# A change to a kernel

A Trainium2 kernel in Tile for eight cores. Each change is traced through the code before it is run; then its result is given, and at the end why.

## The inputs

From the reference program:

~~~python
kernel_name = 'mk_seq_preln_d1_jaxref_r8_a2981b'
_drawn_inputs = setup_float32
def setup_float32(seed: int=0):
    np.random.seed(seed)
    _w = jnp.asarray
    def _L0_attn_setup():
        import jax, jax.numpy as jnp
        import numpy as np
        D_K, D_MODEL, NUM_HEADS = (64, 128, 16)
        def _xavier(key, shape):
            fan_in, fan_out = (shape[-2], shape[-1])
            limit = float(np.sqrt(6.0 / (fan_in + fan_out)))
            return jax.random.uniform(key, shape, jnp.float32, -limit, limit)
        key = jax.random.key(0)
        kx, kq, kk, kv, ko = jax.random.split(key, 5)
        x = jax.random.normal(kx, (2, 256, D_MODEL), dtype=jnp.float32)
        w_q = _xavier(kq, (NUM_HEADS, D_MODEL, D_K))
        w_k = _xavier(kk, (NUM_HEADS, D_MODEL, D_K))
        w_v = _xavier(kv, (NUM_HEADS, D_MODEL, D_K))
        w_o = _xavier(ko, (NUM_HEADS * D_K, D_MODEL))
        return {'x': x, 'w_q': w_q, 'w_k': w_k, 'w_v': w_v, 'w_o': w_o}
    _L0_attn_in = _L0_attn_setup()
    def _L0_ffn_setup():
        import math
        import jax, jax.numpy as jnp
        import numpy as np
        B, S, D, F, E = (8, 256, 128, 512, 8)
        CAPACITY_FACTOR = 1.0
        key = jax.random.key(0)
        k1, k2, k3, k4 = jax.random.split(key, 4)
        x = jax.random.normal(k1, (B, S, D), dtype=jnp.float32)
        Wr = jax.random.normal(k2, (D, E), dtype=jnp.float32) * (1.0 / math.sqrt(D))
        W1 = jax.random.normal(k3, (E, D, F), dtype=jnp.float32) * (1.0 / math.sqrt(D))
        W2 = jax.random.normal(k4, (E, F, D), dtype=jnp.float32) * (1.0 / math.sqrt(F))
        return {'x': x, 'Wr': Wr, 'W1': W1, 'W2': W2}
    _L0_ffn_in = _L0_ffn_setup()
    _d = {'L0_attn_x': _L0_attn_in['x'], 'L0_attn_w_q': _L0_attn_in['w_q'], 'L0_attn_w_k': _L0_attn_in['w_k'], 'L0_attn_w_v': _L0_attn_in['w_v'], 'L0_attn_w_o': _L0_attn_in['w_o'], 'L0_ffn_Wr': _L0_ffn_in['Wr'], 'L0_ffn_W1': _L0_ffn_in['W1'], 'L0_ffn_W2': _L0_ffn_in['W2']}
    _x0 = _d['L0_attn_x']
    _d['L0_attn_x'] = jax.random.normal(jax.random.fold_in(jax.random.key(0), 1), (4, 1024, 128), dtype=_x0.dtype)
    del _x0
    return _d
def setup_float32(seed=0):
    import zlib
    import numpy as np
    out = dict(_drawn_inputs(seed))
    spreads = {}
    factors = {}
    for name, (base, spread) in spreads.items():
        noise = np.random.default_rng([zlib.crc32(name.encode()), seed]).standard_normal(out[name].shape)
        drawn = base * np.exp(spread * noise) if base else spread * noise
        out[name] = jnp.asarray(drawn.astype(out[name].dtype))
    for name, factor in factors.items():
        out[name] = (out[name] * factor).astype(out[name].dtype)
    return out
def setup_inputs():
    return {k: jnp.asarray(v).astype(jnp.bfloat16) for k, v in setup_float32(0).items()}
~~~

## The kernel

This version passes the check below.

~~~python
import numpy as np
import concourse.bass as bass
import concourse.tile as tile
from concourse import mybir
from concourse.libnrt import (
    PhysicalAddress,
    get_dma_mask_from_physical,
    logical_to_physical_core_id,
)
F32 = mybir.dt.float32
BF16 = mybir.dt.bfloat16
U32 = mybir.dt.uint32
ACTF = mybir.ActivationFunctionType
ALU = mybir.AluOpType
AX = mybir.AxisListType
POOL = mybir.EngineType.Pool
CHIP = [list(range(8))]
E_N = 8
CAP = 512.0
EPS = 1e-5
def input_shard_spec():
    return {"L0_attn_x": (("core_a", "core_b"), None, None)}
def route(arm, target_rank):
    rank = arm.logical % 8
    lg = arm.logical - rank + target_rank
    pd = logical_to_physical_core_id(lg, arm.node_id_4, trn_type="TRN2")
    pa = PhysicalAddress.from_phys(pd)
    mask = get_dma_mask_from_physical(arm.pa.phys, pd)
    return pa, mask
def popcount(x):
    return bin(x).count("1")
def kernel(tc, ins, outs):
    nc = tc.nc
    x_in = ins["L0_attn_x"]
    wq_in, wk_in, wv_in = ins["L0_attn_w_q"], ins["L0_attn_w_k"], ins["L0_attn_w_v"]
    wo_in = ins["L0_attn_w_o"]
    wr_in, w1_in, w2_in = ins["L0_ffn_Wr"], ins["L0_ffn_W1"], ins["L0_ffn_W2"]
    out = outs[0]
    with (
        tc.sbuf_pool(name="const", bufs=1) as cp,
        tc.sbuf_pool(name="work", bufs=2) as wp,
        tc.psum_pool(name="psS", bufs=3) as psS,
        tc.psum_pool(name="psM", bufs=1) as psM,
    ):
        xt = cp.tile([128, 8, 128], BF16, name="xt")
        for hf, eng in ((0, nc.sync), (1, nc.scalar)):
            eng.dma_start(
                out=xt[:, 4 * hf:4 * hf + 4, :],
                in_=x_in[0, 512 * hf:512 * hf + 512, :].rearrange("(p j) d -> p j d", j=4),
            )
        nc.scalar.preload_act_table_set("natural_log_exp_and_others")
        spid = nc.sync.partition_id()
        spar = spid % 2
        wk = cp.tile([128, 8, 64], BF16, name="wk")
        wq = cp.tile([128, 8, 64], BF16, name="wq")
        wv = cp.tile([128, 8, 64], BF16, name="wv")
        for t, src in ((wk, wk_in), (wq, wq_in), (wv, wv_in)):
            nc.sync.dma_start(out=t[:], in_=src[bass.ds(spar * 8, 8), :, :].rearrange("h d k -> d h k"))
        wo = cp.tile([128, 4, 128], BF16, name="wo")
        nc.sync.dma_start(out=wo[:], in_=wo_in[bass.ds(spar * 512, 512), :].rearrange("(g p) d -> p g d", p=128))
        tri = nc.inline_tensor(np.tril(np.ones((8, 8), np.float32), -1).copy(), name="tri8")
        prevm = cp.tile([1, 8], F32, name="prevm")
        nc.sync.dma_start(out=prevm[:], in_=tri[bass.ds(spid, 1), :])
        wr = cp.tile([128, 8], BF16, name="wr")
        nc.sync.dma_start(out=wr[:], in_=wr_in[:, :])
        w1 = cp.tile([128, E_N, 512], BF16, name="w1")
        w2 = cp.tile([128, E_N, 4, 128], BF16, name="w2")
        for g in range(2):
            es = slice(4 * g, 4 * g + 4)
            nc.sync.dma_start(out=w1[:, es], in_=w1_in[es, :, :].rearrange("e d f -> d e f"))
            nc.sync.dma_start(out=w2[:, es], in_=w2_in[es, :, :].rearrange("e (p t) d -> p e t d", t=4))
        w1v = w1[:].rearrange("d e (p t) -> d e t p", t=4)
        ppar = nc.gpsimd.partition_id() % 2
        ident = cp.tile([128, 128], BF16, name="ident")
        nc.gpsimd.memset(ident[:], 1.0)
        nc.gpsimd.affine_select(
            out=ident[:], in_=ident[:], compare_op=ALU.is_equal, fill=0.0, base=0,
            pattern=[[-1, 128]], channel_multiplier=1,
        )
        vaug = [cp.tile([128, 8, 2, 65], BF16, name=f"vaug{i}") for i in range(4)]
        for v in vaug:
            nc.gpsimd.memset(v[:, :, :, 64:65], 1.0)
        lst = cp.tile([128, 128], BF16, name="lst")
        nc.gpsimd.memset(lst[:], 1.0)
        nc.gpsimd.affine_select(
            out=lst[:], in_=lst[:], compare_op=ALU.is_gt, fill=0.0, base=0,
            pattern=[[1, 128]], channel_multiplier=-1,
        )
        iota8 = cp.tile([128, 8], F32, name="iota8")
        nc.gpsimd.iota(iota8[:], pattern=[[1, 8]], base=0, channel_multiplier=0, allow_small_or_imprecise_dtypes=True)
        epst = cp.tile([128, 1], F32, name="epst")
        nc.vector.memset(epst[:], EPS)
        ones_row = cp.tile([1, 128], F32, name="ones_row")
        nc.vector.memset(ones_row[:], 1.0)
        ones_col = cp.tile([128, 1], BF16, name="ones_col")
        nc.vector.memset(ones_col[:], 1.0)
        psend = cp.tile([128, 4, 128], BF16, name="psend")
        precv = cp.tile([128, 4, 128], BF16, name="precv")
        cnt_send = cp.tile([1, 8], F32, name="cnt_send")
        cnt_recv = cp.tile([1, 8, 8], F32, name="cnt_recv")
        osend = cp.tile([128, 4, 128], BF16, name="osend")
        orecv = cp.tile([128, 8, 4, 128], BF16, name="orecv")
        nc.gpsimd.memset(orecv[:], 0.0)
        mbank = psM.tile([128, 4, 256], F32, name="mbank")
        mctr = [0]
        def mslot(shape, dt, name):
            k = mctr[0] % 4
            mctr[0] += 1
            ap = mbank[:, k, :]
            if dt == BF16:
                ap = ap.bitcast(BF16)
            n = int(np.prod(shape[1:]))
            ap = ap[:shape[0], :n]
            if len(shape) == 3:
                ap = ap.rearrange("p (a b) -> p a b", a=shape[1])
            return ap
        xn = cp.tile([128, 8, 128], BF16, name="xn")
        xnT = [cp.tile([128, 512], BF16, name=f"xnT{i}") for i in range(2)]
        base = [cp.tile([128, 2, 128], F32, name=f"base{j}") for j in range(4)]
        for hf in range(2):
            st = wp.tile([128, 4, 6], F32, name="st")
            mv = wp.tile([128, 4, 2], F32, name="mv")
            for j in range(4):
                nc.vector.bn_stats(st[:, j, :], xt[:, 4 * hf + j, :])
            for j in range(4):
                nc.vector.bn_aggr(mv[:, j, :], st[:, j, :])
            lnv = wp.tile([128, 4], F32, name="lnv")
            rstd = wp.tile([128, 4], F32, name="rstd")
            nb = wp.tile([128, 4], F32, name="nb")
            nc.scalar.activation(lnv[:], mv[:, :, 1], ACTF.Ln, bias=epst[:])
            nc.scalar.activation(rstd[:], lnv[:], ACTF.Exp, scale=-0.5)
            nc.vector.scalar_tensor_tensor(nb[:], mv[:, :, 0], -1.0, rstd[:], op0=ALU.mult, op1=ALU.mult)
            for j in range(4):
                b = 4 * hf + j
                if j < 2:
                    nc.vector.tensor_scalar(
                        xn[:, b, :], xt[:, b, :], mv[:, j, 0:1], rstd[:, j:j + 1],
                        op0=ALU.subtract, op1=ALU.mult,
                    )
                else:
                    nc.scalar.activation(
                        xn[:, b, :], xt[:, b, :], ACTF.Identity, bias=nb[:, j:j + 1], scale=rstd[:, j:j + 1]
                    )
            tp = mslot([128, 4, 128], BF16, "tp")
            for j in range(4):
                nc.tensor.transpose(tp[:, j, :], xn[:, 4 * hf + j, :], ident[:])
            nc.vector.tensor_copy(xnT[hf][:].rearrange("d (j p) -> d j p", j=4), tp)
        for j in range(4):
            for hf in range(2):
                nc.gpsimd.tensor_tensor(base[j][:, hf], xt[:, 4 * hf + j], xn[:, 4 * hf + j], op=ALU.add)
        KT = [[cp.tile([128, 512], BF16, name=f"KT{i}_{c}") for c in range(2)] for i in range(4)]
        QT = [cp.tile([128, 2, 512], BF16, name=f"QT{i}") for i in range(4)]
        QL = [cp.tile([128, 2, 128], BF16, name=f"QL{i}") for i in range(4)]
        def hpw(w, hp):
            return w[:, 2 * hp:2 * hp + 2, :].rearrange("d h k -> d (h k)")
        def evac(eng, dst, src):
            if eng == "act":
                nc.scalar.copy(dst, src)
            else:
                nc.vector.tensor_copy(dst, src)
        def proj_kq(w, hp, dst, hf, q, eng="dve"):
            ps = mslot([128, 256], F32, "pj")
            nc.tensor.matmul(ps, lhsT=hpw(w, hp), rhs=xnT[hf][:, 256 * q:256 * q + 256], start=True, stop=True)
            evac(eng, dst[:, 256 * q:256 * q + 256], ps)
        def proj_v(hp, b, eng="dve"):
            ps = mslot([128, 2, 128], F32, "pv")
            for j in range(2):
                bb = b + j
                nc.tensor.matmul(
                    ps[:, j, :], lhsT=xnT[bb // 4][:, 128 * (bb % 4):128 * (bb % 4) + 128], rhs=hpw(wv, hp),
                    start=True, stop=True,
                )
            evac(eng, vaug[hp][:, b:b + 2, :, 0:64], ps.rearrange("p j (h k) -> p j h k", h=2))
        def last_q(hp):
            nc.gpsimd.tensor_copy(QL[hp][:, 0, :], QT[hp][:, bass.ds(ppar, 1), 384:512].rearrange("p o c -> p (o c)"))
            nc.gpsimd.tensor_copy(QL[hp][:, 1, :], QT[hp][:, bass.ds(1 - ppar, 1), 384:512].rearrange("p o c -> p (o c)"))
        def proj(hp):
            for hf in range(2):
                for q in range(2):
                    proj_kq(wk, hp, KT[hp][hf], hf, q)
                    yield 132
                for q in range(2):
                    proj_kq(wq, hp, QT[hp][:, hf], hf, q)
                    yield 132
            last_q(hp)
            for b in range(0, 8, 2):
                proj_v(hp, b)
                yield 132
        zb = [cp.tile([128, 512], BF16, name=f"zb{i}") for i in range(8)]
        rcs = cp.tile([128, 8, 8], F32, name="rcs")
        def qcols(hp, qb):
            if qb % 4 == 3:
                return QL[hp][:, qb // 4, :]
            return QT[hp][:, qb // 4, 128 * (qb % 4):128 * (qb % 4) + 128]
        def qk(hp, qb, kh):
            s = psS.tile([128, 2, 4, 128], F32, name="S", tag="S")
            q = qcols(hp, qb)
            for k in range(4):
                for i in range(2):
                    nc.tensor.matmul(
                        s[:, i, k, :], lhsT=KT[hp][kh][64 * i:64 * i + 64, 128 * k:128 * k + 128],
                        rhs=q[64 * i:64 * i + 64, :], start=True, stop=True,
                    )
            p = wp.tile([128, 2, 4, 128], BF16, name="P", tag="P", bufs=8)
            nc.scalar.activation(p[:], s[:], ACTF.Exp, scale=0.125)
            return p
        def pv(hp, qb, ps):
            o = mslot([128, 2, 65], F32, "O")
            for i in range(2):
                for kt in range(8):
                    nc.tensor.matmul(
                        o[:, i, :], lhsT=ps[kt // 4][:, i, kt % 4, :], rhs=vaug[hp][:, kt, i, :],
                        start=(kt == 0), stop=(kt == 7),
                    )
            rc = rcs[:, qb, 2 * hp:2 * hp + 2]
            nc.vector.reciprocal(rc, o[:, :, 64])
            nc.vector.tensor_tensor(
                zb[qb][:, 128 * hp:128 * hp + 128].rearrange("p (i k) -> p i k", i=2),
                o[:, :, 0:64], rc[:, :, None].to_broadcast([128, 2, 64]), op=ALU.mult,
            )
        part = [cp.tile([128, 2, 128], F32, name=f"part{j}") for j in range(3)]
        OH = cp.tile([128, 4, 8], BF16, name="OH")
        prob = cp.tile([128, 4], F32, name="prob")
        hres = cp.tile([128, 4, 128], F32, name="hres")
        hpre = cp.tile([128, 4, 128], F32, name="hpre")
        ysb = cp.tile([128, 4, 128], F32, name="ysb")
        def z_attn(qb, then=None):
            tp = mslot([128, 4, 128], BF16, "ztp")
            for g in range(4):
                nc.tensor.transpose(tp[:, g, :], zb[qb][:, 128 * g:128 * g + 128], ident[:])
            zT = wp.tile([128, 4, 128], BF16, name="zT")
            nc.vector.tensor_copy(zT[:], tp)
            yield 264
            yield None
            a = mslot([128, 128], F32, "attn")
            for g in range(4):
                nc.tensor.matmul(a, lhsT=zT[:, g, :], rhs=wo[:, g, :], start=(g == 0), stop=(g == 3))
            j, hf = qb % 4, qb // 4
            if j < 3:
                nc.vector.tensor_copy(part[j][:, hf, :], a)
            elif hf == 1:
                nc.vector.tensor_copy(psend[:, 3, :], a)
            else:
                nc.vector.tensor_tensor(hres[:, 3, :], a, hpre[:, 3, :], op=ALU.add)
            yield 264
            if then is not None:
                then()
        def moe(j, tail=False):
            if j < 3:
                nc.vector.tensor_tensor(hres[:, j, :], hpre[:, j, :], precv[:, j, :], op=ALU.add)
            h = hres[:, j, :]
            st = wp.tile([128, 6], F32, name="st2")
            mv = wp.tile([128, 2], F32, name="mv2")
            nc.vector.bn_stats(st[:], h)
            nc.vector.bn_aggr(mv[:], st[:])
            lnv = wp.tile([128, 1], F32, name="lnv2")
            rstd = wp.tile([128, 1], F32, name="rstd2")
            nc.scalar.activation(lnv[:], mv[:, 1:2], ACTF.Ln, bias=epst[:])
            nc.scalar.activation(rstd[:], lnv[:], ACTF.Exp, scale=-0.5)
            h2 = wp.tile([128, 128], BF16, name="h2")
            nc.vector.tensor_scalar(h2[:], h, mv[:, 0:1], rstd[:], op0=ALU.subtract, op1=ALU.mult)
            yield None
            yield None
            yield None
            tp = mslot([128, 128], BF16, "h2tp")
            nc.tensor.transpose(tp, h2[:], ident[:])
            h2T = wp.tile([128, 128], BF16, name="h2T")
            nc.vector.tensor_copy(h2T[:], tp)
            yield 66
            yield None
            lg = mslot([128, 8], F32, "lg")
            nc.tensor.matmul(lg, lhsT=h2T[:], rhs=wr[:], start=True, stop=True)
            lgs = wp.tile([128, 8], F32, name="lgs")
            nc.vector.tensor_copy(lgs[:], lg)
            mx = wp.tile([128, 8], F32, name="mx")
            nc.vector.max(mx[:], lgs[:])
            mi = wp.tile([128, 8], U32, name="mi")
            nc.vector.max_index(mi[:], mx[:], lgs[:])
            mif = wp.tile([128, 1], F32, name="mif")
            nc.vector.tensor_copy(mif[:], mi[:, 0:1])
            ohf = wp.tile([128, 8], F32, name="ohf")
            nc.vector.tensor_scalar(ohf[:], iota8[:], mif[:], None, op0=ALU.is_equal)
            nc.vector.tensor_copy(OH[:, j, :], ohf[:])
            nmx = wp.tile([128, 1], F32, name="nmx")
            nc.vector.tensor_scalar(nmx[:], mx[:, 0:1], -1.0, None, op0=ALU.mult)
            ex = wp.tile([128, 8], F32, name="ex")
            se = wp.tile([128, 1], F32, name="se")
            nc.scalar.activation(ex[:], lgs[:], ACTF.Exp, bias=nmx[:], accum_out=se[:])
            nc.vector.reciprocal(prob[:, j:j + 1], se[:])
            yield 30
            hs = {}
            def up(e):
                hs[e] = wp.tile([128, 4, 128], BF16, name="hs", tag="hs", bufs=5)
                for q in range(2):
                    ps = mslot([128, 2, 128], F32, "hT")
                    for t in range(2):
                        nc.tensor.matmul(ps[:, t, :], lhsT=w1v[:, e, 2 * q + t, :], rhs=h2T[:], start=True, stop=True)
                    dst = hs[e][:, 2 * q:2 * q + 2, :]
                    if tail and q == 1:
                        nc.scalar.activation(dst, ps, ACTF.Relu)
                    else:
                        nc.vector.tensor_scalar(dst, ps, 0.0, None, op0=ALU.max)
                    yield 132
            def down(e):
                y = mslot([128, 2, 128], F32, "y")
                for i in range(2):
                    for t in range(4):
                        nc.tensor.matmul(
                            y[:, i, :], lhsT=hs[e + i][:, t, :], rhs=w2[:, e + i, t, :],
                            start=(t == 0), stop=(t == 3),
                        )
                acc = ysb[:, j, :]
                for i in range(2):
                    if e + i == 0:
                        nc.vector.tensor_scalar(acc, y[:, 0, :], ohf[:, 0:1], None, op0=ALU.mult)
                    else:
                        nc.vector.scalar_tensor_tensor(
                            acc, y[:, i, :], ohf[:, e + i:e + i + 1], acc, op0=ALU.mult, op1=ALU.add
                        )
            for e in range(E_N):
                yield from up(e)
                if e % 2 == 0 and e >= 2:
                    down(e - 2)
                    yield 528
            down(6)
            yield 528
        bg = []
        def pump(budget):
            for it in bg:
                it[1] = False
            while budget > 0:
                live = [it for it in bg if not it[1]]
                if not live:
                    return
                for it in live:
                    if budget <= 0:
                        break
                    try:
                        c = next(it[0])
                        if c is None:
                            it[1] = True
                        else:
                            budget -= c
                    except StopIteration:
                        bg.remove(it)
        def drain(gen):
            for it in list(bg):
                if it[0] is gen:
                    for _ in gen:
                        pass
                    bg.remove(it)
        def add(gen):
            bg.append([gen, False])
            return gen
        PA = 4
        with tc.collective(
            replica_groups=CHIP,
            shared_outs=[precv[:], cnt_recv[:], orecv[:]],
            sems=PA + 2,
        ) as cc:
            s_cnt, s_out = cc.sems[PA], cc.sems[PA + 1]
            def send_pair(j):
                n = None
                for arm in tc.SwitchCoreId([POOL], n=256):
                    rank = arm.logical % 8
                    pa, mask = route(arm, rank ^ 1)
                    n = popcount(mask) if n is None else n
                    assert n == popcount(mask)
                    cc.remote_dma(
                        precv[:, j, :], psend[:, j, :], remote_sem=cc.sems[j],
                        pid=pa.pnc, routing_id=pa.rid, dma_engine_mask=mask,
                    )
                cc.wait_inc(cc.sems[j], n, acquire=[precv[:]])
            def pair_done(j):
                o = lambda t, r: t[:, bass.ds(r, 1), :].rearrange("p o d -> p (o d)")
                nc.gpsimd.tensor_copy(psend[:, j, :], o(part[j], 1 - ppar))
                nc.gpsimd.tensor_tensor(hpre[:, j, :], o(part[j], ppar), o(base[j], ppar), op=ALU.add)
                send_pair(j)
                add(moe(j))
            def last_pre():
                send_pair(3)
                nc.gpsimd.tensor_tensor(
                    hpre[:, 3, :], base[3][:, bass.ds(ppar, 1), :].rearrange("p o d -> p (o d)"), precv[:, 3, :],
                    op=ALU.add,
                )
            groups = []
            for hp in range(4):
                groups.append([(hp, 0, 0), (hp, 1, 0)])
                groups.append([(hp, 0, 1), (hp, 1, 1)])
                groups.append([(hp, 4, 0), (hp, 4, 1)])
            for qb in (5, 2, 6, 7, 3):
                for hp in range(4):
                    groups.append([(hp, qb, 0), (hp, qb, 1)])
            for q in range(2):
                proj_kq(wk, 0, KT[0][0], 0, q, "dve" if q == 0 else "act")
                proj_kq(wq, 0, QT[0][:, 0], 0, q, "dve" if q == 0 else "act")
            with tc.manual_schedule(engines={mybir.EngineType.PE}):
                P = {}
                pend = []
                gens = {}
                finished = {}
                def run_pv():
                    while pend:
                        hp, qb = pend.pop(0)
                        pv(hp, qb, (P.pop((hp, qb, 0)), P.pop((hp, qb, 1))))
                        finished[qb] = finished.get(qb, 0) + 1
                        if finished[qb] == 4:
                            then = None
                            if qb in (4, 5, 6):
                                then = (lambda j: (lambda: pair_done(j)))(qb - 4)
                            elif qb == 7:
                                then = last_pre
                            if qb != 3:
                                add(z_attn(qb, then))
                for gi, grp in enumerate(groups):
                    hp0 = grp[0][0]
                    if hp0 in gens:
                        drain(gens.pop(hp0))
                    if gi == 2:
                        pass
                    for u in grp:
                        P[u] = qk(*u)
                    if gi == 0:
                        for q in range(2):
                            proj_kq(wk, 0, KT[0][1], 1, q, "dve")
                        for b in range(0, 4, 2):
                            proj_v(0, b)
                    elif gi == 1:
                        for q in range(2):
                            proj_kq(wq, 0, QT[0][:, 1], 1, q, "dve")
                        last_q(0)
                        for b in range(4, 8, 2):
                            proj_v(0, b)
                    if gi % 3 == 1 and gi < 9:
                        hp = gi // 3 + 1
                        gens[hp] = add(proj(hp))
                    pump(200)
                    run_pv()
                    pump(500)
                    for u in grp:
                        if u[2] == 1:
                            pend.append((u[0], u[1]))
                run_pv()
            for _ in z_attn(3):
                pass
            add(moe(3, True))
            while bg:
                pump(10000)
            s4 = cp.tile([128, 8], BF16, name="s4")
            pj = cp.tile([128, 4, 8], BF16, name="pjx")
            sb = cp.tile([128, 4, 8], BF16, name="sbx")
            nc.vector.memset(pj[:, 0, :], 0.0)
            nc.vector.tensor_copy(pj[:, 1, :], OH[:, 0, :])
            nc.vector.tensor_tensor(pj[:, 2, :], pj[:, 1, :], OH[:, 1, :], op=ALU.add)
            nc.vector.tensor_tensor(pj[:, 3, :], pj[:, 2, :], OH[:, 2, :], op=ALU.add)
            nc.vector.tensor_tensor(s4[:], pj[:, 3, :], OH[:, 3, :], op=ALU.add)
            nc.vector.tensor_copy(sb[:], s4[:, None, :].to_broadcast([128, 4, 8]))
            cps = mslot([1, 8], F32, "cps")
            nc.tensor.matmul(cps, lhsT=ones_col[:], rhs=s4[:], start=True, stop=True)
            nc.vector.tensor_copy(cnt_send[:], cps)
            inc = cc.remote_dma_broadcast_einops(
                cnt_recv[:], cnt_send[:], remote_sem=s_cnt, repeat="R p f -> S p R f"
            )
            cc.wait_inc(s_cnt, inc, acquire=[cnt_recv[:]])
            off = cp.tile([1, 8], F32, name="off")
            cm = cp.tile([1, 8, 8], F32, name="cm")
            nc.vector.tensor_tensor(cm[:], cnt_recv[:], prevm[:, :, None].to_broadcast([1, 8, 8]), op=ALU.mult)
            nc.vector.tensor_reduce(off[:], cm[:].rearrange("o r e -> o e r"), axis=AX.X, op=ALU.add)
            off4 = cp.tile([1, 4, 8], F32, name="off4")
            nc.vector.tensor_copy(off4[:], off[:, None, :].to_broadcast([1, 4, 8]))
            rk = mslot([128, 4, 8], F32, "rk")
            rkf = rk.rearrange("p j e -> p (j e)")
            nc.tensor.matmul(rkf, lhsT=lst[:], rhs=sb[:].rearrange("p j e -> p (j e)"), start=True, stop=False)
            nc.tensor.matmul(rkf, lhsT=ident[:], rhs=pj[:].rearrange("p j e -> p (j e)"), start=False, stop=False)
            nc.tensor.matmul(rkf, lhsT=ones_row[:], rhs=off4[:].rearrange("p j e -> p (j e)"), start=False, stop=True)
            kp = cp.tile([128, 4, 8], F32, name="kp")
            nc.vector.scalar_tensor_tensor(kp[:], rk, CAP, OH[:], op0=ALU.is_lt, op1=ALU.mult)
            keep = cp.tile([128, 4], F32, name="keep")
            nc.vector.tensor_reduce(keep[:], kp[:], axis=AX.X, op=ALU.add)
            cf = cp.tile([128, 4], F32, name="cf")
            nc.vector.tensor_tensor(cf[:], keep[:], prob[:], op=ALU.mult)
            for j in range(4):
                nc.vector.scalar_tensor_tensor(
                    osend[:, j, :], ysb[:, j, :], cf[:, j:j + 1], hres[:, j, :], op0=ALU.mult, op1=ALU.add
                )
            for arm in tc.SwitchCoreId([POOL], n=256):
                rank = arm.logical % 8
                if rank == 0:
                    cnt = 0
                    for r in range(1, 8):
                        lg = arm.logical + r
                        ps_ = logical_to_physical_core_id(lg, arm.node_id_4, trn_type="TRN2")
                        cnt += popcount(get_dma_mask_from_physical(ps_, arm.pa.phys))
                    cc.wait_inc(s_out, cnt, acquire=[orecv[:]])
                else:
                    pa, mask = route(arm, 0)
                    cc.remote_dma(
                        orecv[:, rank], osend[:], remote_sem=s_out,
                        pid=pa.pnc, routing_id=pa.rid, dma_engine_mask=mask,
                    )
            ov = out[:, :, :].rearrange("b s d -> (b s) d").rearrange("(r p j) d -> p r j d", r=8, j=4)
            nc.sync.dma_start(out=ov[:, 0], in_=osend[:])
            nc.sync.dma_start(out=ov[:, 1:8], in_=orecv[:, 1:8])
~~~

## The check

Each version is built for the chip and then run in the instruction-level simulator with its race detector on. The run must end, and the outputs must be finite and agree with the reference within bounds. A version can fail by a data race, a semaphore race, a deadlock, NaN or inf, wrong values, a read of memory that it has not written, or a refusal by the build. The simulator fills memory that was never written with NaN and refuses most reads of bytes that still belong to an earlier tile. Tile gives a tile its slot at its first write; tiles of one tag take their slots in the order in which the code first writes them, while other ready work may be reordered; a deadlock over slots is found when the kernel is built. The race detector takes semaphore waits and drains, with what follows from them, as order. Queue order serves between TensorE's matmuls and transposes, except in the row-tile case below; on another engine it does not order a compute instruction's write after an earlier compute instruction's read, whatever the distance. It also counts as data races, when nothing orders them, two engines on one PSUM bank and 32-partition quadrant, reads included; two matmuls from different row tiles of one tiling mode into one bank and quadrant; and two Pool instructions in which different Q7 cores both read or both write the same 16 partitions, the cores being counted from each operand's start partition. A wait on an engine's compute instruction covers its earlier compute instructions. Most reads of SBUF or PSUM bytes last written under another tensor's name are refused, padding included.

## Change 1, to the kernel above

~~~diff
--- before.py
+++ after.py
@@ -16,6 +16,8 @@
 POOL = mybir.EngineType.Pool
 CHIP = [list(range(8))]
 E_N = 8
+S_BUFS, S_SPLIT, M_BUFS, GROUP = 2, False, 4, 1
+BUDGET = (100, 300)
 CAP = 512.0
 EPS = 1e-5
 def input_shard_spec():
@@ -39,8 +41,8 @@
     with (
         tc.sbuf_pool(name="const", bufs=1) as cp,
         tc.sbuf_pool(name="work", bufs=2) as wp,
-        tc.psum_pool(name="psS", bufs=3) as psS,
-        tc.psum_pool(name="psM", bufs=1) as psM,
+        tc.psum_pool(name="psS", bufs=S_BUFS) as psS,
+        tc.psum_pool(name="psM", bufs=M_BUFS) as psM,
     ):
         xt = cp.tile([128, 8, 128], BF16, name="xt")
         for hf, eng in ((0, nc.sync), (1, nc.scalar)):
@@ -101,19 +103,8 @@
         osend = cp.tile([128, 4, 128], BF16, name="osend")
         orecv = cp.tile([128, 8, 4, 128], BF16, name="orecv")
         nc.gpsimd.memset(orecv[:], 0.0)
-        mbank = psM.tile([128, 4, 256], F32, name="mbank")
-        mctr = [0]
         def mslot(shape, dt, name):
-            k = mctr[0] % 4
-            mctr[0] += 1
-            ap = mbank[:, k, :]
-            if dt == BF16:
-                ap = ap.bitcast(BF16)
-            n = int(np.prod(shape[1:]))
-            ap = ap[:shape[0], :n]
-            if len(shape) == 3:
-                ap = ap.rearrange("p (a b) -> p a b", a=shape[1])
-            return ap
+            return psM.tile(shape, dt, name=name, tag="M")[:]
         xn = cp.tile([128, 8, 128], BF16, name="xn")
         xnT = [cp.tile([128, 512], BF16, name=f"xnT{i}") for i in range(2)]
         base = [cp.tile([128, 2, 128], F32, name=f"base{j}") for j in range(4)]
@@ -193,16 +184,24 @@
                 return QL[hp][:, qb // 4, :]
             return QT[hp][:, qb // 4, 128 * (qb % 4):128 * (qb % 4) + 128]
         def qk(hp, qb, kh):
-            s = psS.tile([128, 2, 4, 128], F32, name="S", tag="S")
             q = qcols(hp, qb)
+            p = wp.tile([128, 2, 4, 128], BF16, name="P", tag="P", bufs=8)
+            if S_SPLIT:
+                s = [psS.tile([128, 4, 128], F32, name="S", tag="S")[:] for _ in range(2)]
+            else:
+                full = psS.tile([128, 2, 4, 128], F32, name="S", tag="S")
+                s = [full[:, 0], full[:, 1]]
             for k in range(4):
                 for i in range(2):
                     nc.tensor.matmul(
-                        s[:, i, k, :], lhsT=KT[hp][kh][64 * i:64 * i + 64, 128 * k:128 * k + 128],
+                        s[i][:, k, :], lhsT=KT[hp][kh][64 * i:64 * i + 64, 128 * k:128 * k + 128],
                         rhs=q[64 * i:64 * i + 64, :], start=True, stop=True,
                     )
-            p = wp.tile([128, 2, 4, 128], BF16, name="P", tag="P", bufs=8)
-            nc.scalar.activation(p[:], s[:], ACTF.Exp, scale=0.125)
+            if S_SPLIT:
+                for i in range(2):
+                    nc.scalar.activation(p[:, i], s[i], ACTF.Exp, scale=0.125)
+            else:
+                nc.scalar.activation(p[:], full[:], ACTF.Exp, scale=0.125)
             return p
         def pv(hp, qb, ps):
             o = mslot([128, 2, 65], F32, "O")
@@ -412,31 +411,31 @@
                                 then = last_pre
                             if qb != 3:
                                 add(z_attn(qb, then))
-                for gi, grp in enumerate(groups):
+                useq = [u for grp in groups for u in grp]
+                for gi in range(0, 64, GROUP):
+                    grp = useq[gi:gi + GROUP]
                     hp0 = grp[0][0]
                     if hp0 in gens:
                         drain(gens.pop(hp0))
                     if gi == 2:
-                        pass
-                    for u in grp:
-                        P[u] = qk(*u)
-                    if gi == 0:
                         for q in range(2):
                             proj_kq(wk, 0, KT[0][1], 1, q, "dve")
                         for b in range(0, 4, 2):
                             proj_v(0, b)
-                    elif gi == 1:
+                    elif gi == 4:
                         for q in range(2):
                             proj_kq(wq, 0, QT[0][:, 1], 1, q, "dve")
                         last_q(0)
                         for b in range(4, 8, 2):
                             proj_v(0, b)
-                    if gi % 3 == 1 and gi < 9:
-                        hp = gi // 3 + 1
+                    for u in grp:
+                        P[u] = qk(*u)
+                    if gi % 6 == 4 and gi // 6 < 3:
+                        hp = gi // 6 + 1
                         gens[hp] = add(proj(hp))
-                    pump(200)
+                    pump(BUDGET[0])
                     run_pv()
-                    pump(500)
+                    pump(BUDGET[1])
                     for u in grp:
                         if u[2] == 1:
                             pend.append((u[0], u[1]))
~~~

### Trace

1. Hunks in order.
 - Constants: `S_BUFS, S_SPLIT, M_BUFS, GROUP = 2, False, 4, 1` and `BUDGET = (100, 300)`.
 - Pools: `psS` goes from 3 to 2 buffers, `psM` from 1 to 4.
 - `mslot`: the hand-rotated `mbank` (four 1 KiB slots) becomes a fresh `psM` tile with tag "M" per call.
 - `qk`: the `p` tile is declared earlier, and `full[:, 0]`, `full[:, 1]` replace `s[:, i]`; the split branch is off.
 - Main loop: 32 groups become 64 single units. The head-0 projections move from after `qk` at trips 0 and 1 to before `qk` at trips 2 and 4. The triggers `gi % 3 == 1` become `gi % 6 == 4`, and the pump budgets change.

2. PSUM space. An "S" tile is 2·4·128·4 = 4096 bytes, two banks; two of them take four banks. The largest "M" shape is [128, 2, 128] F32, 1024 bytes, padded to a bank; four take four banks. The total is 8 of 8 banks, so it fits.

3. Are the new operands legal? `full[:, 0]` is bytes 0 to 2047 and `full[:, 1]` bytes 2048 to 4095, so each lies in one bank. The two `i` halves contract over partitions 0-63 and 64-127, which are different row tiles, and they write different banks; the Trainium skill's PSUM page makes only same-bank writes from different row tiles a collision. The BF16 `mslot` tiles hold transposes, which write the input dtype. No operand fault here.

4. Could "M" slots deadlock? Every caller consumes its slot before the next yield: `proj_kq` evacuates at once, `pv` does reciprocal and multiply at once, and `z_attn` copies `tp` and later `a`. In `moe`, `tp`, `lg`, `ps` and `y` are read before the yield that follows. No tile spans another caller's allocation, so four rotating slots advance. Tag "P" has eight slots; the order (hp,0,0), (hp,1,0), (hp,0,1), (hp,1,1) with a one-trip lag keeps about four live. No cycle is found.

5. Main loop, first trips. `useq` starts (0,0,0), (0,1,0), (0,0,1), (0,1,1), (0,4,0), (0,4,1), then (1,0,0).
 - gi = 0 and 1: `qk` reads `KT[0][0]` and `QT[0][:, 0]`, both projected before the loop.
 - gi = 2: the block writes `KT[0][1]`, then `proj_v(0, b)` for b = 0, 2, so `vaug[0]` blocks 0 to 3. Then `qk(0,0,1)` reads `KT[0][1]`, already written.
 - gi = 4: `QT[0][:, 1]` is written before `qk(0,4,0)` reads it.
 The keys and queries thus arrive on time. The values remain: when is the first `pv`?

6. The suspicion: does `pv(0, 0)` precede the write of `vaug[0]` blocks 4 to 7? At the end of gi = 2 the unit (0,0,1) has `u[2] == 1`, so `pend.append((u[0], u[1]))` stores (0, 0). At gi = 3, after `qk(0,1,1)` and `pump(BUDGET[0])`, `run_pv()` pops it. `P` holds (0,0,0) from gi = 0 and (0,0,1) from gi = 2, so the pops succeed.
 `pv` then runs `for kt in range(8)` with `rhs=vaug[hp][:, kt, i, :]`, 65 columns. Blocks kt = 4 to 7 are written by `for b in range(4, 8, 2): proj_v(0, b)`, which stands under `elif gi == 4:`. That is one trip later.

7. Does any earlier line write those bytes? The only other writer is `nc.gpsimd.memset(v[:, :, :, 64:65], 1.0)`, which fills column 64 alone. Columns 0 to 63 of blocks 4 to 7 have no writer before this read. `bg` is still empty at gi = 3, because `gens[1]` is first added at gi = 4 (4 % 6 == 4), and `proj(1)` writes `vaug[1]` in any case.
 Before the change, (0,0) was queued at the end of group 1, and `proj_v(0, 4)`, `proj_v(0, 6)` were issued within group 1, so `pv` in group 2 saw complete values.

8. Could the scheduler move the write ahead? PE lies in `tc.manual_schedule(engines={mybir.EngineType.PE})`, and dependencies follow the traced order: the later evacuation into `vaug[0]` is a write after the read by `pv`. It therefore waits for `pv`, not the reverse. The ordering is kept, so this is no race and no deadlock; the matmuls read 64 columns of blocks 4 to 7 that nothing has written. `cp` is a single-buffer constant pool and `vaug0` has its own name, so no earlier tile legitimately owns those bytes. The simulator fills them with NaN.

9. Later triggers. `gi % 6 == 4` gives hp = 1, 2, 3 at gi = 4, 10, 16, and heads 1 to 3 first appear at gi = 6, 12, 18, where `drain` finishes the generator before `qk`. Those heads therefore have complete `vaug`. The slice loop covers units 0 to 63, the last (3,3,1), and the final `run_pv()` handles it.

10. The smaller pumps. `z_attn(7)` is added at gi = 56, when the fourth `pv` of qb 7 runs, and its `then` writes `hpre[:, 3, :]`. `z_attn(3)` after the loop reads that. From gi = 56 to 63 there are fifteen pump calls left, and three resumptions past the yields finish the generator. With two or three `moe` generators ahead of it, `pump(300)` usually reaches the third live item, as an `up` step costs 132. A full count is not needed for the verdict; this is at most a secondary risk.

11. Weighing. PSUM space, bank placement, slot rotation and the later heads hold. The certain fault, on every schedule and every core, is at gi = 3: `pv(0, 0)` reads `vaug[0][:, 4:8, :, 0:64]` one trip before its first write. The forecast is a read of memory never written.

Verdict before the run: it reads memory that it has not written, or goes out of bounds (chance of passing: 3 in 100).

### Result

The version read memory that it had not written, or went out of bounds.

~~~text
concourse.bass_interp.WorkerFailure: Worker process crashed during simulation: 1 (exit code 1), 2 (exit code 1), 3 (exit code 1), 4 (exit code 1), 5 (exit code 1), 6 (exit code 1), 7 (exit code 1), 8 (exit code 1)
Worker 1 raised RuntimeError: Attempt to read data for sbuf tensor vaug0_135 (id: 16) accessed memory that's partially uninitialized
(The other workers' errors are in this exception's `raised`, and on stderr.)
~~~

## Trying a fix

Steps 6 to 8 already found it: `vaug0_135` in the message is `vaug[0]`, read at gi = 3. All four `proj_v` calls of head 0 must precede that trip; tracing them at gi = 2 supplies this, beside the first half, and keeps unit grouping and lag.

~~~diff
--- before.py
+++ after.py
@@ -421,5 +421,5 @@
                         for q in range(2):
                             proj_kq(wk, 0, KT[0][1], 1, q, "dve")
-                        for b in range(0, 4, 2):
+                        for b in range(0, 8, 2):
                             proj_v(0, b)
                     elif gi == 4:
@@ -427,6 +427,4 @@
                             proj_kq(wq, 0, QT[0][:, 1], 1, q, "dve")
                         last_q(0)
-                        for b in range(4, 8, 2):
-                            proj_v(0, b)
                     for u in grp:
                         P[u] = qk(*u)
~~~

Blocks 0 to 7 of `vaug[0]` are written in trip 2, before `pv(0, 0)` in trip 3, from `xnT` tiles complete before the loop. PSUM stays at 8 banks, and each `proj_v` frees its slot at once. The hidden risk is `hpre[:, 3, :]`: counting the pumps, `moe(2)` ends and `z_attn(7)` reaches `last_pre` at gi = 58, before `z_attn(3)`. The three `moe` generators never overlap, so five `hs` slots suffice. A pass is likely. Chance of passing: 90 in 100.

The patched version passed the check.

The pass bears out that all eight blocks of `vaug[0]` are now written before `pv(0, 0)` reads them; the patched version was not run on a chip. The four calls need not precede trip 3 as a whole: a place in trip 3 before `run_pv()` would also put the writes before the read. The patch cures the fault and keeps single-unit trips, both pools and `BUDGET`. It gives up spreading head 0's four `proj_v` calls over trips 2 and 4: all now stand before `qk(0,0,1)`. The pass also agrees with the count that puts `last_pre` at gi = 58. Heads 1 to 3 need no mending, since `drain` completes them.

## Why change 1 failed

The rule is that a version can fail by a read of memory that it has not written; it comes from the check. A block that produces an operand must stand before its first consumer in the traced order, because a later write only waits for the earlier read. Before the change, all of `vaug[0]` was written by the end of group 1, ahead of the `run_pv()` of group 2. A chip would be harmed too (not run): by the code's order, the product would use whatever those SBUF bytes held, so attention output would be wrong.

The trace in hindsight. The forecast was right, and steps 6 and 7 decided it. Recounted, the 8 of 8 banks, the triggers at gi = 4, 10, 16 and the fifteen pump calls from gi = 56 all hold.

Step 8 rests partly on an inference about `tc.manual_schedule`; the message agrees that the read came first. Step 10 left as an estimate whether `z_attn(7)` finishes before `z_attn(3)` reads `hpre[:, 3, :]`. Its words "two or three `moe` generators ahead of it" are false: when `z_attn(7)` is added at gi = 56, only `moe(2)` is still in `bg`. Stepping through the pumps puts the end of `z_attn(7)` at gi = 58, in trips and budgets that the patch leaves alone. The patched version passed with them, so that risk did not come true in the simulator.

To carry over. When a loop's trip size changes, run the first trips by hand with the new size and the new `gi ==` triggers, and check that each producer block still precedes, in the traced order, the first read of its output; it may stand in the same trip.
